# Causal attention over latent keys, then a routed expert feed-forward layer

A Trainium2 kernel in raw Bass, and a series of changes to it. Each change is traced through the code, then its result is given.

`make_timeline` builds one list, `TIMELINE`, and every engine walks it in order and emits its own part of each entry. Eight attention blocks (four 512-token chunks times two groups) run before the experts: TensorE computes scores (`p1`, `p2`) and products (`pv`), ScalarE takes exponentials, and VectorE scales `acc` into `ylat` at `yl`. Each chunk then passes through `post_out`, two normalisations and the routing steps, and the `gu`, `down` and `fin` entries compute the experts and store the output. The names "ln", "misc" and "post" in `TAKES` and `GIVES` keep chains that share a buffer apart in the list. Semaphore counts taken from list positions (`MISC`, `LN`, `NORMED`, `SLOT`) order the engines, and SP and GpSimd issue the DMAs.

## The inputs

The reference program's inputs, by name, type and shape:

~~~text
L0_attn_x: float32 [2, 1024, 128]
L0_attn_wq: float32 [128, 1024]
L0_attn_wk_down: float32 [128, 64]
L0_attn_wv_down: float32 [128, 64]
L0_attn_wk_up: float32 [32, 128]
L0_attn_wv_up: float32 [32, 128]
L0_attn_wo: float32 [1024, 128]
L0_ffn_gate_weight: float32 [32, 128]
L0_ffn_gate_bias: float32 [32]
L0_ffn_w_gate: float32 [32, 128, 64]
L0_ffn_w_up: float32 [32, 128, 64]
L0_ffn_w_down: float32 [32, 64, 128]
L0_ffn_shared_w_gate: float32 [128, 64]
L0_ffn_shared_w_up: float32 [128, 64]
L0_ffn_shared_w_down: float32 [64, 128]
L0_ffn_anchor_w_gate: float32 [16, 128, 32]
L0_ffn_anchor_w_up: float32 [16, 128, 32]
L0_ffn_anchor_w_down: float32 [16, 32, 128]
~~~

## The kernel

This version passes the check below. Parts that the changes do not touch are left out, as marked.

~~~python
from contextlib import ExitStack
import concourse.bass as bass
from concourse import mybir
ACT = mybir.ActivationFunctionType
ALU = mybir.AluOpType
AX = mybir.AxisListType
F32 = mybir.dt.float32
F32R = mybir.dt.float32r
BF16 = mybir.dt.bfloat16
U32 = mybir.dt.uint32
P = 128
B, T, D = 2, 1024, 128
HEADS, GROUPS, HD, LAT = 8, 2, 128, 32
REP = HEADS // GROUPS
CH = 512
TPC = CH // P
CPB = T // CH
NCH = B * CPB
NT = B * T // P
SCALE = HD ** -0.5
EPS = 1e-5
QROWS = 3 * LAT
KROWS = QROWS + 3
MASK = -1e30
E, EI = 32, 64
L, LI = 16, 32
SI = 64
EG, ETOP, GTOP = 4, 6, 2
EPG = E // EG
ET, LT = E * EI // P, L * LI // P
MT = ET + LT + 1
WROWS = 3 * E + L
ROUTED_SCALE, ANCHOR_ALPHA = 0.2, 0.1
BIG = 3.0e38
SENTINEL = 3.2e38
CHUNKS = [(b, c if b == 0 else CPB - 1 - c) for b in range(B) for c in range(CPB)]
CHUNK = [CPB * b + c for b, c in CHUNKS]
BLOCKS = [(b, c, g) for b, c in CHUNKS for g in range(GROUPS)]
NB = len(BLOCKS)
SBANKS = 6
KTBUF = 3
EXP_LAG = 0
TAIL = 4
PV_LAG = 3
PV_STEP = 2
YL_LAG = 1
QRING = 3
MISC_KINDS = ("xT", "kproj", "vproj", "proj", "shift", "rb", "post_out", "post_T", "post_logits", "post_cwT", "fin_T")
ROUTE_STEPS = 9
PACE = 3
QUIET = ("load", "scale", "wsplit", "post_add", "fin_add")
TAKES = {"xn_mom": {"ln"}, "post_out": {"ln", "misc", "post"}, "fin_T": {"ln", "misc"}}
GIVES = {"xT": {"ln"}, "post_nrm": {"misc"}, "post_T": {"ln"}, "post_cwT": {"post"}, "fin_nrm": {"misc"}, "fin_add": {"ln"}}
def make_timeline():
    line = []
    slots = 0
    held = set()
    agenda = []
    def put(ev):
        line.append(ev)
        held.update(TAKES.get(ev[0], ()))
        held.difference_update(GIVES.get(ev[0], ()))
    def chain(*steps):
        agenda.append([slots + steps[0][0], list(steps)])
    def may(ev):
        needs = set(TAKES.get(ev[0], ()))
        if ev[0] in MISC_KINDS:
            needs.add("misc")
        return not needs & held
    def tick(limit=1, tensor=True):
        for c in list(agenda):
            while c[1] and c[0] <= slots and may(c[1][0][1]):
                ev = c[1][0][1]
                loud = ev[0] not in QUIET
                if loud and (limit == 0 or (ev[0] in MISC_KINDS and not tensor)):
                    break
                limit -= loud
                put(ev)
                c[1].pop(0)
                if c[1]:
                    c[0] = slots + c[1][0][0]
            if not c[1]:
                agenda.remove(c)
    def until(ev):
        nonlocal slots
        while ev not in line:
            slots += 1
            tick(2)
    def product():
        ev = pvs.pop(0)[1]
        n, kt, h = ev[1:]
        if n >= 1 and (kt, h) == (0, 0):
            until(("yl", n - 1))
        put(ev)
        if (kt, h) == (block_kts(n) - 1, 1):
            until(("rb", n))
            if n >= GROUPS:
                until(("post_out", n // GROUPS - 1))
            steps = [(YL_LAG, ("yl", n))]
            if BLOCKS[n][2] == GROUPS - 1:
                steps += post(n // GROUPS)
            agenda.insert(0, [slots + steps[0][0], steps])
    def slot(ev):
        nonlocal slots
        pair = ev if ev[0] == "pair" else None
        if pair:
            n = pair[1][1]
            until(("proj", n))
            for c in range(BLOCKS[n][1] + 1):
                until(("kproj", BLOCKS[n][0] * CPB + c))
            for step in pair[1:]:
                put(step)
        else:
            until(("shift", ev[1]))
            put(ev)
        slots += 1
        if pair:
            exps.append([slots + EXP_LAG, pair])
            if pair == p1(n)[-1]:
                scale = [(1, ("scale", n))] if BLOCKS[n][1] else []
                agenda.insert(0, [slots + EXP_LAG, [(0, ("split", n)), (1, ("shift", n)), *scale, (1, ("rs", n)), (2, ("rb", n))]])
        while exps and exps[0][0] <= slots:
            for step in exps.pop(0)[1][1:]:
                put(("exp", *step[1:]))
        if ev[0] == "p2" and ev[3] == 1:
            pvs.extend([slots + PV_LAG + PV_STEP * h, ("pv", ev[1], ev[2], h)] for h in range(2))
        due = bool(pvs) and pvs[0][0] <= slots
        if due:
            product()
        tick(1, not due)
    def post(m):
        return ([(1, ("post_out", m)), (2, ("post_mom", m)), (2, ("post_nrm", m)), (0, ("post_add", m)), (PACE, ("post_mom2", m)),
                 (PACE, ("post_nrm2", m)), (PACE, ("post_T", m)), (PACE, ("post_logits", m))]
                + [(PACE, ("route", m, r)) for r in range(ROUTE_STEPS)] + [(PACE, ("post_cwT", m))])
    def tokens(c):
        return [(1, ("xn_mom", c)), (2, ("xn_nrm", c)), (2, ("xT", c)), (2, ("kproj", c)), (2, ("vproj", c))]
    pvs = []
    exps = []
    def p1(n):
        c = BLOCKS[n][1]
        steps = [("p1", n, i, j, h) for i in range(TPC) for j in range(REP) for h in range(c + 1)]
        return [("pair", *steps[k:k + 2]) for k in range(0, len(steps), 2)]
    for ev in [("xn_mom", 0), ("xn_nrm", 0), ("xT", 0), ("setup_T",), ("kproj", 0), ("setup_am",), ("proj", 0), ("vproj", 0), ("load", 0)]:
        put(ev)
    chain((2, ("proj", 1)))
    chain(*tokens(1))
    chain(*tokens(2), *tokens(3))
    p1s = [ev for n in range(NB) for ev in p1(n)]
    p2s = [[("p2", n, kt, p) for kt in range(block_kts(n)) for p in range(2)] for n in range(NB)]
    done = 0
    def lead(upto):
        nonlocal done
        while done < upto:
            slot(p1s[done])
            done += 1
    lead(len(p1(0)))
    at, mark, goal = 0, 0, len(p1(0))
    for n in range(NB):
        if n in (2, 4):
            which = n // 2 - 1
            chain(*[(2, ("wsplit", which, t)) for t in range(0, MT, 3)], *([(0, ("load", 1))] if which == 0 else []))
        for x, ev in enumerate(p2s[n]):
            left = len(p2s[n]) - x
            if x == 0 and n == 0:
                agenda.insert(0, [slots + 3, [(0, ("proj", 2))]])
            if left == TAIL // 2 and n + 3 < NB:
                agenda.insert(0, [slots, [(0, ("proj", n + 3))]])
            if left == TAIL and n >= 0:
                mark, goal = at, goal + (len(p1(n + 1)) if n + 1 < NB else 0)
            slot(ev)
            at += 1
            step = n if left > TAIL else n + 1
            more = len(p1(step + 1)) if step + 1 < NB else 0
            span = len(p2s[0]) - TAIL if step == 0 else len(p2s[min(step, NB - 1)])
            lead(goal + -(-more * (at - mark) // span))
    while pvs:
        slots += 1
        product()
    while any(c[1][0][1][0] == "yl" for c in agenda):
        slots += 1
        tick()
    for k in range(NCH * MT + 2):
        if k < NCH * MT:
            until(("post_cwT", k // MT))
            put(("gu", k // MT, k % MT))
        if k >= 2:
            m, t = divmod(k - 2, MT)
            put(("down", m, t))
            if t == MT - 1:
                put(("fin_copy", m))
                chain((2, ("fin_T", m)), (3, ("fin_mom", m)), (2, ("fin_nrm", m)), (0, ("fin_add", m)))
        slots += 2
        tick()
    while agenda:
        slots += 1
        tick()
    return line
def block_kts(n):
    return TPC * (BLOCKS[n][1] + 1)
TIMELINE = make_timeline()
SLOT = {ev: u for u, ev in enumerate(e for e in TIMELINE if e[0] in ("p1", "p2"))}
EXP = {("p1" if ev[0] == "exp" else "p2", *ev[1:]): k for k, ev in enumerate(e for e in TIMELINE if e[0] in ("exp", "p2"))}
P1_LAST = {ev[1]: ev for ev in SLOT if ev[0] == "p1"}
def place_scores():
    bank, before, users, at = {}, {}, [0] * SBANKS, 0
    for ev in SLOT:
        width = 2 if ev[0] == "p2" else 1
        assert at % width == 0
        bank[ev] = at
        before[ev] = max(users[at:at + width])
        users[at:at + width] = [EXP[ev] + 1] * width
        at = (at + width) % SBANKS
    return bank, before
BANK, EXPS_BEFORE = place_scores()
MISC = {ev: k for k, ev in enumerate(e for e in TIMELINE if e[0] in MISC_KINDS)}
P1 = {ev: k for k, ev in enumerate(e for e in TIMELINE if e[0] == "p1")}
PV = {ev: k for k, ev in enumerate(e for e in TIMELINE if e[0] == "pv")}
LN = {ev: k for k, ev in enumerate(e for e in TIMELINE if e[0] in ("xn_mom", "post_mom", "post_mom2", "fin_mom"))}
WSPLITS = range(0, MT, 3)
def build(nc, x, wq, wk_down, wv_down, wk_up, wv_up, wo, gate_weight, gate_bias, w_gate, w_up, w_down,
          shared_w_gate, shared_w_up, shared_w_down, anchor_w_gate, anchor_w_up, anchor_w_down, out):
    with ExitStack() as ctx:
        def sb(name, shape, dt=F32):
            return ctx.enter_context(nc.sbuf_tensor(name, shape, dt))
        def sem(name):
            return ctx.enter_context(nc.semaphore(name))
        x_sb = sb("x_sb", [P, NT, D])
        xT_hi = sb("xT_hi", [P, NT * P], F32R)
        xT_lo = sb("xT_lo", [P, NT * P], F32R)
        kst = sb("kst", [P, GROUPS, B * T], F32R)
        qst = sb("qst", [P, QRING, REP, CH], F32R)
        v_sb = sb("v_sb", [P, NT, GROUPS * LAT])
        q_hi = sb("q_hi", [P, CH], F32R)
        q_lo = sb("q_lo", [P, CH], F32R)
        k_hi = sb("k_hi", [GROUPS * LAT, CH], F32R)
        k_lo = sb("k_lo", [GROUPS * LAT, CH], F32R)
        probs = sb("probs", [P, KTBUF, REP, CH])
        ylat = sb("ylat", [P, GROUPS, CH])
        raw = sb("raw", [P, 3 * HEADS * HD])
        w_hi = sb("w_hi", [P, 2, MT, P], F32R)
        w_lo = sb("w_lo", [P, 2, MT, P], F32R)
        wd = sb("wd", [P, MT, D])
        wkv = sb("wkv", [P, P])
        wkv_hi = sb("wkv_hi", [P, P], F32R)
# ... lines 245 to 249 left out
        a_lo = sb("a_lo", [P, HEADS * LAT], F32R)
        m_sb = sb("m_sb", [P, GROUPS, D])
        gwT_hi = sb("gwT_hi", [P, E], F32R)
        gwT_lo = sb("gwT_lo", [P, E], F32R)
# ... lines 254 to 257 left out
        mask2 = sb("mask2", [P, P], BF16)
        sel = sb("sel", [WROWS, MT - 1, P], BF16)
        anchor_lo = sb("anchor_lo", [P, L])
        lower = sb("lower", [P, EG, EG])
        half = sb("half", [P, 1])
        nmax_h = sb("nmax_h", [P, 2, TPC, REP, CPB])
        sums_h = sb("sums_h", [P, 2, TPC, REP, CPB])
        nmax = sb("nmax", [P, TPC, REP])
        scales = sb("scales", [P, TPC, REP, CPB])
        scaled = sb("scaled", [P, TPC, REP, CPB])
        sums = sb("sums", [P, TPC, REP])
        rsum = sb("rsum", [P, TPC, REP])
        rsum_w = sb("rsum_w", [P, TPC, REP, LAT])
        nm_rest = sb("nm_rest", [P, 2, TPC, REP])
        nm3 = sb("nm3", [P, TPC, 3, REP], BF16)
        shift_rows = sb("shift_rows", [3 * REP, 2, CH], F32R)
        rb = sb("rb", [P, 2, CH])
        stats = sb("stats", [P, TPC, 6])
        mv = sb("mv", [P, TPC, 2])
        var_eps = sb("var_eps", [P, TPC])
        rstd = sb("rstd", [P, TPC])
        normed = sb("normed", [P, TPC, D])
        enx = sb("enx", [P, TPC, E])
        score = sb("score", [P, TPC, E])
        biased = sb("biased", [P, TPC, E])
        top_g = sb("top_g", [P, TPC, EG, 8])
        gscore = sb("gscore", [P, TPC, EG])
        above = sb("above", [P, TPC, EG, EG])
        ties = sb("ties", [P, TPC, EG, EG])
        rank = sb("rank", [P, TPC, EG])
        gtake = sb("gtake", [P, TPC, EG])
        gout = sb("gout", [P, TPC, EG])
        cand = sb("cand", [P, TPC, E + 2])
        cand_rep = sb("cand_rep", [P, TPC, E + 2])
        top8 = sb("top8", [P, TPC, 8])
        top_at = sb("top_at", [P, TPC, 8], U32)
        best = sb("best", [P, TPC])
        wsum = sb("wsum", [P, TPC])
        cw = sb("cw", [P, 2, TPC, E])
        dist = sb("dist", [P, 2, TPC, L])
        weights = sb("weights", [P, TPC, WROWS], BF16)
        cwT = sb("cwT", [WROWS, NCH, CH], BF16)
        moe = probs[:].rearrange("p a j n -> p (a j) n")
        oT = moe[:, 6, :]
        y_out = moe[:, 8:10, :].rearrange("p r (t d) -> p r t d", d=D)
        wq_sb = raw[:, 0:HEADS * HD]
        wo_sb = raw[:, HEADS * HD:2 * HEADS * HD].rearrange("p (h d) -> p h d", d=D)
        wqT = raw[:, 2 * HEADS * HD:3 * HEADS * HD].rearrange("p (h d) -> p h d", d=D)
        w_raw = raw[:, 0:MT * P].rearrange("p (t c) -> p t c", c=P)
        ps = ctx.enter_context(nc.psum_tensor("ps", [P, 6, CH], F32))
        acc = ctx.enter_context(nc.psum_tensor("acc", [P, CH], F32))
        misc = ctx.enter_context(nc.psum_tensor("misc", [P, CH], F32))
        misc_bf = misc[:].bitcast(BF16)
        def keys_of(ev):
            _, n, i, j, h = ev
            return CH if h < BLOCKS[n][1] else P * (i + 1)
        x_in = [sem(f"x_in{c}") for c in range(NCH)]
        kv_w_in = sem("kv_w_in")
        up_w_in = sem("up_w_in")
        attn_w_in = sem("attn_w_in")
        bias_in = sem("bias_in")
        gu_w_in = sem("gu_w_in")
        down_w_in = sem("down_w_in")
        consts = sem("consts")
        var_ready = sem("var_ready")
        rstd_ready = sem("rstd_ready")
        normed_ready = sem("normed_ready")
        wT_full = sem("wT_full")
        wqT_ready = sem("wqT_ready")
# ... lines 327 to 335 left out
        k_in = [sem(f"k_in{c}") for c in range(NCH)]
        q_in = [sem(f"q_in{r}") for r in range(QRING)]
        shift_in = [sem(f"shift_in{r}") for r in range(QRING)]
        slot_full = sem("slot_full")
        slot_free = sem("slot_free")
# ... lines 341 to 344 left out
        rsum_ready = sem("rsum_ready")
        shift_ready = sem("shift_ready")
        pv_done = sem("pv_done")
        ylat_ready = sem("ylat_ready")
# ... lines 349 to 362 left out
        HILO = {ev: k for k, ev in enumerate(e for e in TIMELINE if e[0] in ("xT", "kproj", "proj", "post_T"))}
# ... lines 364 to 367 left out
        def _(sp):
            def load_inner(experts, anchors, shared):
                sp.dma_start(w_raw[:, 0:ET, :].rearrange("p t (e i) -> p (t e) i", i=EI), experts.rearrange("e d i -> d e i")).then_inc(gu_w_in, 16)
                sp.dma_start(w_raw[:, ET:ET + LT, :].rearrange("p t (e i) -> p (t e) i", i=LI), anchors.rearrange("e d i -> d e i")).then_inc(gu_w_in, 16)
                for r in range(2):
                    sp.dma_start(w_raw[:, MT - 1, SI * r:SI * r + SI], shared).then_inc(gu_w_in, 16)
            for c in range(NCH):
                if c == 1:
                    sp.dma_start(wkv[:, 0:GROUPS * LAT], wk_down).then_inc(kv_w_in, 16)
                    sp.dma_start(wkv[:, GROUPS * LAT:], wv_down).then_inc(kv_w_in, 16)
                    sp.dma_start(small[:, 0, :], wk_up).then_inc(up_w_in, 16)
                    sp.dma_start(small[:, 1, :], wv_up).then_inc(up_w_in, 16)
                    sp.dma_start(small[:, 2, :], gate_weight).then_inc(up_w_in, 16)
                    sp.dma_start(wq_sb, wq).then_inc(attn_w_in, 16)
                    sp.dma_start(wo_sb, wo.rearrange("(h p) d -> p h d", p=P)).then_inc(attn_w_in, 16)
                sp.dma_start(x_sb[:, TPC * c:TPC * c + TPC, :], x_rows[:, TPC * c:TPC * c + TPC, :]).then_inc(x_in[c], 16)
            sp.dma_start(bias[:], gate_bias.partition_broadcast(P)).then_inc(bias_in, 16)
            sp.dma_start(wd[:, 0:ET, :], w_down.rearrange("e i d -> (e i) d").rearrange("(t p) d -> p t d", p=P)).then_inc(down_w_in, 16)
            sp.dma_start(wd[:, ET:ET + LT, :], anchor_w_down.rearrange("e i d -> (e i) d").rearrange("(t p) d -> p t d", p=P)).then_inc(down_w_in, 16)
            sp.dma_start(wd[0:SI, MT - 1, :], shared_w_down).then_inc(down_w_in, 16)
            for ev in TIMELINE:
                kind = ev[0]
                if ev == ("load", 0):
                    sp.wait_ge(setup_done, 1)
                    load_inner(w_gate, anchor_w_gate, shared_w_gate)
                elif ev == ("load", 1):
                    sp.wait_ge(split_done, len(WSPLITS))
                    load_inner(w_up, anchor_w_up, shared_w_up)
                elif kind == "kproj":
                    c = ev[1]
                    sp.wait_ge(lo_ready, HILO[ev] + 1)
                    for g in range(GROUPS):
                        rows = slice(LAT * g, LAT * g + LAT)
                        for r, part in enumerate((k_hi, k_lo, k_hi)):
                            sp.dma_start(kst[LAT * r:LAT * r + LAT, g, CH * c:CH * c + CH].bitcast(F32), part[rows, :].bitcast(F32)).then_inc(k_in[c], 16)
                elif kind == "proj":
                    n = ev[1]
                    sp.wait_ge(lo_ready, HILO[ev] + 1)
                    if n >= QRING:
                        last = n - QRING
                        sp.wait_ge(slot_full, SLOT["p2", last, block_kts(last) - 1, 1] + 1)
                    for r, part in enumerate((q_hi, q_hi, q_lo)):
                        for j in range(REP):
                            sp.dma_start(qst[LAT * r:LAT * r + LAT, n % QRING, j, :].bitcast(F32), part[LAT * j:LAT * j + LAT, :].bitcast(F32)).then_inc(q_in[n % QRING], 16)
                elif kind == "fin_add":
                    m = ev[1]
                    sp.wait_ge(y_ready, m + 1)
                    sp.dma_start(out_rows[:, TPC * CHUNK[m]:TPC * CHUNK[m] + TPC, :], y_out[:, m % 2]).then_inc(y_stored[m % 2], 16)
            for r in range(2):
                sp.wait_ge(y_stored[r], 16 * (NCH // 2))
        @block.gpsimd
        def _(pool):
            links = [0]
            def link(ins):
                links[0] += 1
                ins.then_inc(pool_link, 1)
                pool.wait_ge(pool_link, links[0])
            link(nc.gpsimd.memset(ident[:], 0.0))
            nc.gpsimd.affine_select(out=ident[:], in_=ident[:], compare_op=ALU.not_equal, fill=1.0, base=0,
                                    pattern=[[-1, P]], channel_multiplier=1).then_inc(consts, 1)
            nc.gpsimd.memset(half[:], -0.5).then_inc(consts, 1)
            def rstd_of(ev):
                pool.wait_ge(var_ready, LN[ev] + 1)
                link(nc.gpsimd.tensor_scalar(var_eps[:], mv[:, :, 1], EPS, None, ALU.add))
                nc.gpsimd.tensor_tensor(rstd[:], var_eps[:], half[:].to_broadcast([P, TPC]), ALU.pow).then_inc(rstd_ready, 1)
            pool.wait_ge(consts, 2)
            rstd_of(("xn_mom", 0))
            link(nc.gpsimd.memset(ident_bf[:], 0.0))
            nc.gpsimd.affine_select(out=ident_bf[:], in_=ident_bf[:], compare_op=ALU.not_equal, fill=1.0, base=0,
# ... lines 437 to 441 left out
            nc.gpsimd.affine_select(out=mask2[:], in_=mask2[:], compare_op=ALU.is_ge, fill=MASK, base=0,
                                    pattern=[[1, P]], channel_multiplier=-1).then_inc(consts, 1)
            pool.wait_ge(consts, 5)
            nc.gpsimd.memset(kst[QROWS:KROWS, :, :].bitcast(F32), 1.0).then_inc(consts, 1)
            pool.wait_ge(consts, 6)
            rstd_of(("xn_mom", 1))
            link(nc.gpsimd.memset(sel[:], 0.0))
            for part in range(3):
                v = sel[:, 0:ET, :].rearrange("p t (e i) -> p t e i", e=2)
                link(nc.gpsimd.affine_select(out=v, in_=v, compare_op=ALU.not_equal, fill=1.0, base=-E * part,
                                             pattern=[[-2, ET], [-1, 2], [0, EI]], channel_multiplier=1))
            v = sel[:, ET:ET + LT, :].rearrange("p t (e i) -> p t e i", e=P // LI)
            nc.gpsimd.affine_select(out=v, in_=v, compare_op=ALU.not_equal, fill=1.0, base=-3 * E,
                                    pattern=[[-(P // LI), LT], [-1, P // LI], [0, LI]], channel_multiplier=1).then_inc(consts, 1)
            nc.gpsimd.iota(anchor_lo[:], pattern=[[E // L, L]], base=0, channel_multiplier=0,
                           allow_small_or_imprecise_dtypes=True).then_inc(consts, 1)
            link(nc.gpsimd.memset(lower[:], 0.0))
            nc.gpsimd.affine_select(out=lower[:], in_=lower[:], compare_op=ALU.is_ge, fill=1.0, base=0,
                                    pattern=[[-1, EG], [1, EG]], channel_multiplier=0).then_inc(consts, 1)
            nc.gpsimd.memset(cand[:, :, E:E + 2], SENTINEL).then_inc(consts, 1)
            pool.wait_ge(down_w_in, 48)
            nc.gpsimd.tensor_scalar(wd[:, ET:ET + LT, :], wd[:, ET:ET + LT, :], ANCHOR_ALPHA, None, ALU.mult).then_inc(anchors_scaled, 1)
            for ev in TIMELINE:
                kind = ev[0]
                if ev in LN and ev not in (("xn_mom", 0), ("xn_mom", 1)):
                    rstd_of(ev)
                elif kind == "shift":
                    n = ev[1]
                    pool.wait_ge(shift_ready, n + 1)
                    for r in range(3):
                        pool.dma_start(qst[QROWS + r:QROWS + r + 1, n % QRING, :, :].bitcast(F32), shift_rows[REP * r:REP * r + REP, n % 2, :].bitcast(F32)).then_inc(shift_in[n % QRING], 16)
                elif kind == "post_add":
                    m = ev[1]
                    rows = x_sb[:, TPC * CHUNK[m]:TPC * CHUNK[m] + TPC, :]
                    pool.wait_ge(normed_ready, NORMED["post_nrm", m] + 1)
                    nc.gpsimd.tensor_tensor(rows, rows, normed[:], ALU.add).then_inc(resid_ready, 1)
                elif kind == "fin_add":
                    m = ev[1]
                    pool.wait_ge(normed_ready, NORMED["fin_nrm", m] + 1)
                    if m >= 2:
                        pool.wait_ge(y_stored[m % 2], 16 * (m // 2))
                    nc.gpsimd.tensor_tensor(y_out[:, m % 2], x_sb[:, TPC * CHUNK[m]:TPC * CHUNK[m] + TPC, :], normed[:], ALU.add).then_inc(y_ready, 1)
                elif kind == "wsplit":
                    _, a, t = ev
                    if t == 0:
                        pool.wait_ge(gu_w_in, 16 * 4 * (a + 1))
                    ts = slice(t, min(MT, t + 3))
                    link(nc.gpsimd.tensor_copy(w_hi[:, a, ts, :], w_raw[:, ts, :]))
                    nc.gpsimd.tensor_tensor(w_lo[:, a, ts, :], w_raw[:, ts, :], w_hi[:, a, ts, :].bitcast(F32), ALU.subtract).then_inc(split_done, 1)
        CONSTS = 10
        @block.scalar
        def _(act):
            def evacuate_hi(ev, dst, src):
                act.wait_ge(misc_full, MISC[ev] + 1)
                nc.scalar.activation(dst, src, ACT.Copy).then_inc(hi_ready, 1)
            for ev in TIMELINE:
# ... lines 498 to 504 left out
                elif kind == "kproj":
                    c = ev[1]
                    if c >= 1:
                        act.wait_ge(k_in[c - 1], 16 * 3 * GROUPS)
                    evacuate_hi(ev, k_hi[:], misc[0:GROUPS * LAT, :])
                elif kind == "proj":
                    n = ev[1]
                    if n >= 1:
                        act.wait_ge(q_in[(n - 1) % QRING], 16 * 3 * REP * ((n - 1) // QRING + 1))
                    evacuate_hi(ev, q_hi[:], misc[:])
                elif kind == "exp":
# ... lines 516 to 536 left out
                elif kind == "gu":
# ... lines 538 to 541 left out
                    if k == 0:
                        act.wait_ge(pv_done, len(PV))
                    nc.scalar.activation(moe[0:rows, k % 2, :], ps[0:rows, 3 * (k % 2), :], ACT.Silu).then_inc(silu_ready, 1)
                elif kind == "fin_copy":
                    m = ev[1]
                    act.wait_ge(down_done, MT * (m + 1))
                    if m >= 1:
                        act.wait_ge(misc_full, MISC["fin_T", m - 1] + 1)
                    nc.scalar.activation(oT, acc[:], ACT.Copy).then_inc(oT_ready, 1)
        @block.vector
        def _(dve):
            links = [0]
            def link(ins):
                links[0] += 1
                ins.then_inc(vec_link, 1)
                dve.wait_ge(vec_link, links[0])
            def moments(src):
                for t in range(TPC):
                    last = nc.vector.bn_stats(stats[:, t, :], src[:, t, :])
                link(last)
                for t in range(TPC):
                    last = nc.vector.bn_aggr(mv[:, t, :], stats[:, t, :])
                last.then_inc(var_ready, 1)
# ... lines 565 to 581 left out
            def evacuate_lo(ev, dst, src, hi):
                dve.wait_ge(misc_full, MISC[ev] + 1)
                dve.wait_ge(hi_ready, HILO[ev] + 1)
                nc.vector.tensor_tensor(dst, src, hi.bitcast(F32), ALU.subtract).then_inc(lo_ready, 1)
            def halves(dst_hi, dst_lo, src):
                link(nc.vector.tensor_copy(dst_hi, src))
                return nc.vector.tensor_tensor(dst_lo, src, dst_hi.bitcast(F32), ALU.subtract)
            for ev in TIMELINE:
# ... lines 590 to 603 left out
                elif kind == "setup_am":
# ... lines 605 to 609 left out
                    dve.wait_ge(am_full, 2)
                    nc.vector.tensor_copy(m_sb[:].rearrange("p g d -> p (g d)"), ps[:, 4, 0:GROUPS * D]).then_inc(setup_done, 1)
                elif kind == "xT":
                    c = ev[1]
# ... lines 614 to 620 left out
                elif kind == "vproj":
                    c = ev[1]
                    dve.wait_ge(misc_full, MISC[ev] + 1)
                    nc.vector.tensor_copy(v_sb[:, TPC * c:TPC * c + TPC, :].rearrange("p t l -> p (t l)"),
                                          misc[:, 0:TPC * GROUPS * LAT]).then_inc(misc_free, 1)
                elif kind == "p1":
                    _, n, i, j, h = ev
# ... lines 628 to 630 left out
                elif kind == "split":
# ... lines 632 to 639 left out
                    if n >= 1:
                        dve.wait_ge(misc_full, MISC["shift", n - 1] + 1)
                    for part in range(3):
                        ins = nc.vector.tensor_copy(nm3[:, :, part, :], left)
# ... lines 644 to 649 left out
                elif kind == "shift":
                    n = ev[1]
                    dve.wait_ge(misc_full, MISC[ev] + 1)
                    if n >= 2:
                        dve.wait_ge(shift_in[(n - 2) % QRING], 48 * ((n - 2) // QRING + 1))
                    nc.vector.tensor_copy(shift_rows[:, n % 2, :], misc[0:3 * REP, :]).then_inc(shift_ready, 1)
                elif kind == "rs":
                    n = ev[1]
# ... lines 658 to 665 left out
                    if n >= 1:
                        dve.wait_ge(misc_full, MISC["rb", n - 1] + 1)
                    nc.vector.tensor_copy(rsum_w[:], rsum[:].unsqueeze(3).to_broadcast([P, TPC, REP, LAT])).then_inc(rsum_ready, 1)
                elif kind == "rb":
                    n = ev[1]
# ... lines 671 to 674 left out
                elif kind == "yl":
# ... lines 676 to 679 left out
                    if n >= GROUPS:
                        dve.wait_ge(misc_full, MISC["post_out", n // GROUPS - 1] + 1)
                    nc.vector.tensor_tensor(ylat[:, g, :], acc[:], rb[:, n % 2, :], ALU.mult).then_inc(ylat_ready, 1)
                elif kind == "post_mom":
                    m = ev[1]
                    dve.wait_ge(misc_full, MISC["post_out", m] + 1)
                    moments(misc[:].rearrange("p (t d) -> p t d", d=D))
                elif kind == "post_nrm":
# ... lines 688 to 768 left out
                elif kind == "gu":
# ... lines 770 to 776 left out
                    if t == MT - 1:
                        nc.vector.tensor_tensor(moe[0:rows, 4 + k % 2, :], moe[0:rows, k % 2, :], ps[0:rows, bank + 1, :], ALU.mult).then_inc(h_ready, 1)
                    else:
                        link(nc.vector.tensor_tensor(moe[:, 2 + k % 2, :], moe[:, k % 2, :], ps[:, bank + 1, :], ALU.mult))
                        nc.vector.tensor_tensor(moe[:, 4 + k % 2, :], moe[:, 2 + k % 2, :], ps[:, bank + 2, :], ALU.mult).then_inc(h_ready, 1)
                elif kind == "fin_mom":
                    m = ev[1]
# ... lines 784 to 789 left out
        def _(pe):
            def misc_turn(ev):
# ... lines 792 to 797 left out
                elif before[0] == "shift":
                    pe.wait_ge(shift_ready, before[1] + 1)
                elif before[0] == "post_logits":
                    pe.wait_ge(logits_read, before[1] + 1)
# ... lines 802 to 807 left out
            def three(dst, lhs, rhs):
                nc.tensor.matmul(dst, lhs[0], rhs[0], start=True, stop=False)
                nc.tensor.matmul(dst, lhs[0], rhs[1], start=False, stop=False)
                return nc.tensor.matmul(dst, lhs[1], rhs[0], start=False, stop=True)
            for ev in TIMELINE:
# ... lines 813 to 867 left out
                elif kind == "p1":
                    _, n, i, j, h = ev
                    b, c, g = BLOCKS[n]
                    if (i, j, h) == (0, 0, 0):
                        pe.wait_ge(q_in[n % QRING], 16 * 3 * REP * (n // QRING + 1))
                        for cc in range(c + 1):
                            pe.wait_ge(k_in[CPB * b + cc], 16 * 3 * GROUPS)
                        pe.wait_ge(consts, 6)
                    if EXPS_BEFORE[ev]:
# ... lines 877 to 898 left out
                elif kind == "p2":
# ... lines 900 to 904 left out
                    if (kt, p) == (0, 0):
                        pe.wait_ge(shift_in[n % QRING], 48 * (n // QRING + 1))
                    pe.wait_ge(slot_free, EXPS_BEFORE[ev])
                    at = T * b + P * kt
# ... lines 909 to 931 left out
                elif kind == "post_out":
                    m = ev[1]
                    misc_turn(ev)
                    pe.wait_ge(ylat_ready, GROUPS * (m + 1))
                    for t in range(TPC):
                        for g in range(GROUPS):
# ... lines 938 to 954 left out
                elif kind == "gu":
# ... lines 956 to 959 left out
                    if k == 0:
                        pe.wait_ge(split_done, 2 * len(WSPLITS))
                        pe.wait_ge(slot_free, len(SLOT))
                    if t == 0:
# ... lines 964 to 972 left out
                elif kind == "down":
# ... lines 974 to 980 left out
                    if t == 0 and m >= 1:
                        pe.wait_ge(oT_ready, m)
                    nc.tensor.matmul(acc[:], wd[0:rows, t, :], moe[0:rows, 4 + k % 2, :], start=(t == 0), stop=(t == MT - 1)).then_inc(down_done, 1)
                elif kind == "fin_T":
                    m = ev[1]
# ... lines 986 to 990 left out
MISC_ORDER = sorted(MISC, key=MISC.get)
FREED = {ev: k for k, ev in enumerate(e for e in MISC_ORDER if e[0] in ("vproj", "rb"))}
SCALED = {ev: k for k, ev in enumerate(e for e in TIMELINE if e[0] == "scale")}
NORMED_ORDER = [e for e in TIMELINE if e[0] in ("xn_nrm", "post_nrm", "post_nrm2", "fin_nrm")]
NORMED = {ev: k for k, ev in enumerate(NORMED_ORDER)}
_NAMES = ["attn_x", "attn_wq", "attn_wk_down", "attn_wv_down", "attn_wk_up", "attn_wv_up", "attn_wo", "ffn_gate_weight", "ffn_gate_bias",
          "ffn_w_gate", "ffn_w_up", "ffn_w_down", "ffn_shared_w_gate", "ffn_shared_w_up", "ffn_shared_w_down", "ffn_anchor_w_gate",
          "ffn_anchor_w_up", "ffn_anchor_w_down"]
def kernel(**inputs):
# ... lines 1000 to 1004 left out
    for name in _NAMES:
        a = np.ascontiguousarray(inputs[f"L0_{name}"])
        arrays[f"in_{name}"] = a
        args.append(nc.dram_tensor(f"in_{name}", a.shape, mybir.dt.from_np(a.dtype), kind="ExternalInput").ap())
    args.append(nc.dram_tensor("result", (B, T, D), F32, kind="ExternalOutput").ap())
# ... lines 1010 to 1013 left out
~~~

## The check

Each version is built for the chip and then run in the instruction-level simulator with its race detector on. The run must end, and the outputs must be finite and agree with the reference within bounds. A version can fail by a data race (a PSUM bank conflict among them), a semaphore race, a deadlock, NaN or inf, wrong values, a read of memory that it has not written, or a refusal by the build. The simulator fills memory that was never written with NaN and refuses most reads of bytes that still belong to an earlier tile.

## Change 1, to the kernel above

~~~diff
--- before.py
+++ after.py
@@ -47,7 +47,7 @@
 QRING = 3
 MISC_KINDS = ("xT", "kproj", "vproj", "proj", "shift", "rb", "post_out", "post_T", "post_logits", "post_cwT", "fin_T")
 ROUTE_STEPS = 9
-PACE = 3
+PACE = 2
 QUIET = ("load", "scale", "wsplit", "post_add", "fin_add")
 TAKES = {"xn_mom": {"ln"}, "post_out": {"ln", "misc", "post"}, "fin_T": {"ln", "misc"}}
 GIVES = {"xT": {"ln"}, "post_nrm": {"misc"}, "post_T": {"ln"}, "post_cwT": {"post"}, "fin_nrm": {"misc"}, "fin_add": {"ln"}}
@@ -94,8 +94,6 @@
         put(ev)
         if (kt, h) == (block_kts(n) - 1, 1):
             until(("rb", n))
-            if n >= GROUPS:
-                until(("post_out", n // GROUPS - 1))
             steps = [(YL_LAG, ("yl", n))]
             if BLOCKS[n][2] == GROUPS - 1:
                 steps += post(n // GROUPS)
@@ -162,7 +160,7 @@
         for x, ev in enumerate(p2s[n]):
             left = len(p2s[n]) - x
             if x == 0 and n == 0:
-                agenda.insert(0, [slots + 3, [(0, ("proj", 2))]])
+                agenda.insert(0, [slots, [(0, ("proj", 2))]])
             if left == TAIL // 2 and n + 3 < NB:
                 agenda.insert(0, [slots, [(0, ("proj", n + 3))]])
             if left == TAIL and n >= 0:
@@ -409,6 +407,11 @@
                     for r, part in enumerate((q_hi, q_hi, q_lo)):
                         for j in range(REP):
                             sp.dma_start(qst[LAT * r:LAT * r + LAT, n % QRING, j, :].bitcast(F32), part[LAT * j:LAT * j + LAT, :].bitcast(F32)).then_inc(q_in[n % QRING], 16)
+                elif kind == "shift":
+                    n = ev[1]
+                    sp.wait_ge(shift_ready, n + 1)
+                    for r in range(3):
+                        sp.dma_start(qst[QROWS + r:QROWS + r + 1, n % QRING, :, :].bitcast(F32), shift_rows[REP * r:REP * r + REP, n % 2, :].bitcast(F32)).then_inc(shift_in[n % QRING], 16)
                 elif kind == "fin_add":
                     m = ev[1]
                     sp.wait_ge(y_ready, m + 1)
@@ -465,11 +468,6 @@
                 kind = ev[0]
                 if ev in LN and ev not in (("xn_mom", 0), ("xn_mom", 1)):
                     rstd_of(ev)
-                elif kind == "shift":
-                    n = ev[1]
-                    pool.wait_ge(shift_ready, n + 1)
-                    for r in range(3):
-                        pool.dma_start(qst[QROWS + r:QROWS + r + 1, n % QRING, :, :].bitcast(F32), shift_rows[REP * r:REP * r + REP, n % 2, :].bitcast(F32)).then_inc(shift_in[n % QRING], 16)
                 elif kind == "post_add":
                     m = ev[1]
                     rows = x_sb[:, TPC * CHUNK[m]:TPC * CHUNK[m] + TPC, :]
~~~

The change lowers `PACE` to 2, drops the `until` on `post_out` in `product`, queues `("proj", 2)` three slots earlier and issues the `shift` DMAs from SP. Two things are to be checked: whether each `yl` follows, in the timeline, the `post_out` whose `misc_full` it awaits, and whether SP's in-order waits on `shift_ready`, `lo_ready` and `slot_full` form no cycle with the other engines.

With `PACE = 2`, counting `slots` puts `post_out` 0, 1 and 2 at 60, 124 and 181. `post_cwT` 1 at 159 has given "post" back before `post_out` 2 falls due at 180. The entries that wait on them are `yl` 2 and 3 at 90 and 122, `yl` 4 and 5 at 154 and 179, and `yl` 6 and 7 at 193 and 201. Each `yl` therefore waits on an earlier entry without the `until`.

On SP, `shift` n waits for `shift_ready` and `proj` n for `lo_ready`, both raised by VectorE at the same entry. One wait points forward: `proj` n from 3 on waits for `slot_full` of the last `p2` of block n - 3. That `proj` is queued at `left == TAIL // 2` and lands between that block's last two `p2`. No `shift` lies between them. TensorE waits on `shift_in` only at `(kt, p) == (0, 0)` and on `q_in` and `k_in` only at `(i, j, h) == (0, 0, 0)`, all already passed there.

So TensorE reaches the last `p2` without anything queued behind `proj` on SP. `proj` 2 is below `QRING` and takes no `slot_full` wait.

Verdict: it passes the check.

Result: the version passed the check.

## Change 2, on top of change 1

~~~diff
--- before.py
+++ after.py
@@ -47,7 +47,7 @@
 QRING = 3
 MISC_KINDS = ("xT", "kproj", "vproj", "proj", "shift", "rb", "post_out", "post_T", "post_logits", "post_cwT", "fin_T")
 ROUTE_STEPS = 9
-PACE = 2
+PACE = 3
 QUIET = ("load", "scale", "wsplit", "post_add", "fin_add")
 TAKES = {"xn_mom": {"ln"}, "post_out": {"ln", "misc", "post"}, "fin_T": {"ln", "misc"}}
 GIVES = {"xT": {"ln"}, "post_nrm": {"misc"}, "post_T": {"ln"}, "post_cwT": {"post"}, "fin_nrm": {"misc"}, "fin_add": {"ln"}}
@@ -94,6 +94,8 @@
         put(ev)
         if (kt, h) == (block_kts(n) - 1, 1):
             until(("rb", n))
+            if n >= GROUPS:
+                until(("post_out", n // GROUPS - 1))
             steps = [(YL_LAG, ("yl", n))]
             if BLOCKS[n][2] == GROUPS - 1:
                 steps += post(n // GROUPS)
@@ -297,7 +299,7 @@
         cwT = sb("cwT", [WROWS, NCH, CH], BF16)
         moe = probs[:].rearrange("p a j n -> p (a j) n")
         oT = moe[:, 6, :]
-        y_out = moe[:, 8:10, :].rearrange("p r (t d) -> p r t d", d=D)
+        y_out = ylat[:].rearrange("p r (t d) -> p r t d", d=D)
         wq_sb = raw[:, 0:HEADS * HD]
         wo_sb = raw[:, HEADS * HD:2 * HEADS * HD].rearrange("p (h d) -> p h d", d=D)
         wqT = raw[:, 2 * HEADS * HD:3 * HEADS * HD].rearrange("p (h d) -> p h d", d=D)
~~~

The change sets `PACE` back to 3, restores the `until` on `post_out` in `product` and lays `y_out` over `ylat`. Two things are to be checked: whether the last `post_out` has finished reading `ylat` before the first `fin_add` writes `y_out`, and whether the `shift` DMAs on SP still reach their place in the queue without a wait cycle under this timeline.

`fin_add` 0 writes `y_out[:, 0]`, now `ylat[:, 0, :]`, where `yl` 6 left its result for `post_out` 3. `post_out` 2 goes in at `slots` = 185. In the `gu` loop a tick comes every two slots, so steps spaced by 3 advance by 4: `post_T` 2 is at 207, the last `route` of chunk 2 at 247, and `post_cwT` 2 falls due for the tick at 251. `fin_copy` 0 comes at 245 and `fin_T` 0 at 249, taking "ln" and "misc". `fin_nrm` 0 and `fin_add` 0 follow at 255, `post_cwT` 2 at 257, and `post_out` 3, which needs "post", at 259.

`fin_add` 0 needs `normed_ready` at 11, which counts neither `post_nrm` 3 nor `post_nrm2` 3. `post_out` 3 needs `ylat_ready` at 8, raised by `yl` 7, and `fin_add` raises only `y_ready`, for which TensorE does not wait.

The `shift` DMAs are in order: SP's one forward wait, `slot_full` at `proj`, spans only the last `p2` of an older block, with no `shift` between. The overlay fails: TensorE's read of `ylat` is unordered against GpSimd's earlier write.

Verdict: it fails with a data race.

Result: the version failed with a data race.

~~~text
RaceCondition: Single-core race (core 0)
READ(ylat) without proper synchronization with prior op WRITE(ylat) which is Pool instruction #79, but this READ is only synchronized with Pool instructions through #78.
Prior Instruction I-404 :  PL TensorTensor wait:S[normed_ready]>=11 out=[dt.float32@ylat_set:[[1024, 128], [1, 512]]] in=[dt.float32@x_sb_set:[[2048, 128], [1, 512]], dt.float32@normed_set:[[512, 128], [1, 512]]] op=AluOpType.add  update:S[y_ready]++1
Current Instruction I-5225 :  PE Matmult wait:S[ylat_ready]>=8 out=[dt.float32@misc_set:[[512, 128], [1, 128]]] in=[dt.float32@m_sb_set:[[256, 128], [1, 128]], dt.float32@ylat_set:[[1024, 128], [1, 128]]] start_tensor_calc=True stop_tensor_calc=False tile_size=(128, 128) tile_position=(0, 0) 
~~~

## Change 3, on top of change 1

~~~diff
--- before.py
+++ after.py
@@ -297,7 +297,7 @@
         cwT = sb("cwT", [WROWS, NCH, CH], BF16)
         moe = probs[:].rearrange("p a j n -> p (a j) n")
         oT = moe[:, 6, :]
-        y_out = moe[:, 8:10, :].rearrange("p r (t d) -> p r t d", d=D)
+        y_out = ylat[:].rearrange("p r (t d) -> p r t d", d=D)
         wq_sb = raw[:, 0:HEADS * HD]
         wo_sb = raw[:, HEADS * HD:2 * HEADS * HD].rearrange("p (h d) -> p h d", d=D)
         wqT = raw[:, 2 * HEADS * HD:3 * HEADS * HD].rearrange("p (h d) -> p h d", d=D)
@@ -407,11 +407,6 @@
                     for r, part in enumerate((q_hi, q_hi, q_lo)):
                         for j in range(REP):
                             sp.dma_start(qst[LAT * r:LAT * r + LAT, n % QRING, j, :].bitcast(F32), part[LAT * j:LAT * j + LAT, :].bitcast(F32)).then_inc(q_in[n % QRING], 16)
-                elif kind == "shift":
-                    n = ev[1]
-                    sp.wait_ge(shift_ready, n + 1)
-                    for r in range(3):
-                        sp.dma_start(qst[QROWS + r:QROWS + r + 1, n % QRING, :, :].bitcast(F32), shift_rows[REP * r:REP * r + REP, n % 2, :].bitcast(F32)).then_inc(shift_in[n % QRING], 16)
                 elif kind == "fin_add":
                     m = ev[1]
                     sp.wait_ge(y_ready, m + 1)
@@ -468,6 +463,11 @@
                 kind = ev[0]
                 if ev in LN and ev not in (("xn_mom", 0), ("xn_mom", 1)):
                     rstd_of(ev)
+                elif kind == "shift":
+                    n = ev[1]
+                    pool.wait_ge(shift_ready, n + 1)
+                    for r in range(3):
+                        pool.dma_start(qst[QROWS + r:QROWS + r + 1, n % QRING, :, :].bitcast(F32), shift_rows[REP * r:REP * r + REP, n % 2, :].bitcast(F32)).then_inc(shift_in[n % QRING], 16)
                 elif kind == "post_add":
                     m = ev[1]
                     rows = x_sb[:, TPC * CHUNK[m]:TPC * CHUNK[m] + TPC, :]
~~~

The change lays `y_out` over `ylat` and issues the `shift` DMAs from GpSimd again instead of SP. Two things are to be checked: whether every `yl` write and `post_out` read of `ylat` is ordered before the `fin_add` that writes `y_out`, and whether GpSimd's in-order waits on `shift_ready`, `var_ready` and `gu_w_in` can all be met in the timeline order.

With `PACE = 2`, `post_out` 2 is at `slots` = 181, `post_cwT` 2 at 225 and `post_out` 3 at 227. `fin_copy` 0 stands at 245, so no `fin` step precedes 247. On GpSimd `rstd_of(ev)` for `post_mom` 3 comes before `fin_add` 0 and waits for `var_ready` at 11. VectorE raises that count at the end of `moments`, after `dve.wait_ge(misc_full, MISC["post_out", m] + 1)` with m = 3. `post_out` 3 itself waits for `ylat_ready` at 8, all eight `yl` writes. TensorE's matmuls complete in program order, so the earlier `post_out` reads are covered too. Every access to `ylat` for attention precedes the first write of `y_out`.

None of GpSimd's waits points forward in the list. `shift` n waits for `shift_ready` at n + 1, raised by VectorE at that entry. `rstd_of` waits for `var_ready` of its own entry. `wsplit` waits for `gu_w_in` at 64 and 128: `load` 0 is among the first entries, and `load` 1 follows the seventh `wsplit` of the first set, which satisfies SP's `split_done` wait of 7, and precedes the second set. GpSimd's waits can all be met in order.

Verdict: it passes the check.

Result: the version passed the check.

## Change 4, to the kernel above

~~~diff
--- before.py
+++ after.py
@@ -47,7 +47,7 @@
 QRING = 3
 MISC_KINDS = ("xT", "kproj", "vproj", "proj", "shift", "rb", "post_out", "post_T", "post_logits", "post_cwT", "fin_T")
 ROUTE_STEPS = 9
-PACE = 3
+PACE = 4
 QUIET = ("load", "scale", "wsplit", "post_add", "fin_add")
 TAKES = {"xn_mom": {"ln"}, "post_out": {"ln", "misc", "post"}, "fin_T": {"ln", "misc"}}
 GIVES = {"xT": {"ln"}, "post_nrm": {"misc"}, "post_T": {"ln"}, "post_cwT": {"post"}, "fin_nrm": {"misc"}, "fin_add": {"ln"}}
~~~

The change raises `PACE` from 3 to 4, which spaces the steps of each `post` chain further apart in the timeline. Two things are to be checked: whether each `post_out` still precedes the `yl` that waits for it and can get its `ln`, `misc` and `post` holds, and whether the waits on `misc_full` and `normed_ready` still match the order in which the buffers are reused.

`post_out` 0 and 1 go in at `slots` = 60 and 130, before `yl` 2 at 90 and `yl` 4 at 154. `post_out` 2 falls due at 180, but chunk 1 still holds "post". At the last `pv` of block 6, at 191, `product` runs `until(("post_out", n // GROUPS - 1))`. Its ticks place the last two `route` steps of chunk 1 at 193 and 197, `post_cwT` 1 at 201 and `post_out` 2 at 202. "ln" and "misc" are free by then, and the chain holding `post_out` 3 is not yet queued. `yl` 6 follows at 204, so its wait points back.

`MISC`, `NORMED` and `LN` are numbered from the finished `TIMELINE`, so each count matches the new order. "ln" is held from `post_out` to `post_T` and from `fin_T` to `fin_add`, which keeps two chains out of `normed`. "misc" works the same way: `fin_T` 0 takes it at 260, `post_cwT` 2 waits for `fin_nrm` 0 at 266 and goes in at 268, and `post_out` 3 at 270. `fin_add` 0 at 266 writes row 8 of `moe`, apart from `ylat`, which `post_out` 3 reads.

Verdict: it passes the check.

Result: the version passed the check.

## Change 5, to the kernel above

~~~diff
--- before.py
+++ after.py
@@ -409,6 +409,11 @@
                     for r, part in enumerate((q_hi, q_hi, q_lo)):
                         for j in range(REP):
                             sp.dma_start(qst[LAT * r:LAT * r + LAT, n % QRING, j, :].bitcast(F32), part[LAT * j:LAT * j + LAT, :].bitcast(F32)).then_inc(q_in[n % QRING], 16)
+                elif kind == "shift":
+                    n = ev[1]
+                    sp.wait_ge(shift_ready, n + 1)
+                    for r in range(3):
+                        sp.dma_start(qst[QROWS + r:QROWS + r + 1, n % QRING, :, :].bitcast(F32), shift_rows[REP * r:REP * r + REP, n % 2, :].bitcast(F32)).then_inc(shift_in[n % QRING], 16)
                 elif kind == "fin_add":
                     m = ev[1]
                     sp.wait_ge(y_ready, m + 1)
@@ -465,11 +470,6 @@
                 kind = ev[0]
                 if ev in LN and ev not in (("xn_mom", 0), ("xn_mom", 1)):
                     rstd_of(ev)
-                elif kind == "shift":
-                    n = ev[1]
-                    pool.wait_ge(shift_ready, n + 1)
-                    for r in range(3):
-                        pool.dma_start(qst[QROWS + r:QROWS + r + 1, n % QRING, :, :].bitcast(F32), shift_rows[REP * r:REP * r + REP, n % 2, :].bitcast(F32)).then_inc(shift_in[n % QRING], 16)
                 elif kind == "post_add":
                     m = ev[1]
                     rows = x_sb[:, TPC * CHUNK[m]:TPC * CHUNK[m] + TPC, :]
~~~

The change moves the three `shift` DMAs of each block, with their wait on `shift_ready`, from the GpSimd queue to the SP queue. Two things are to be checked: whether SP's in-order waits on `shift_ready`, `slot_full`, `lo_ready` and `split_done` form no cycle, and whether the `p2` reads of a `qst` slot end before the DMAs overwrite its rows from `QROWS` on.

All queues walk `TIMELINE` in order. SP's wait at `shift` n is `shift_ready` at n + 1, raised by VectorE at the same entry. `lo_ready` at `kproj` and `proj` is raised likewise, and `load` 1 waits for `split_done` at 7, after the seven `wsplit` entries of the first set. Only `proj` n from 3 on looks ahead, to `slot_full` of the last `p2` of block n - 3. That `proj` lies between that block's last two `p2`, with no `shift` between. TensorE's waits on `shift_in` and `q_in` stand only at a block's first `p2` and first `p1`, already passed there. No cycle forms.

`p1` pairs of block n run `until(("proj", n))` before the chain with `shift` n is queued, so `proj` n precedes `shift` n on SP. Its `slot_full` wait covers the last `p2` reading slot `n % QRING`. The Trainium skill's TensorE page states that matmuls complete in program order, so all reads of block n - 3 have ended. Three DMAs add 48 to `shift_in[n % QRING]`. The next user of that semaphore, block n + 3, starts only after these were counted in full, so 48 means that this block's rows have landed.

Verdict: it passes the check.

Result: the version passed the check.

## Change 6, to the kernel above

~~~diff
--- before.py
+++ after.py
@@ -94,8 +94,6 @@
         put(ev)
         if (kt, h) == (block_kts(n) - 1, 1):
             until(("rb", n))
-            if n >= GROUPS:
-                until(("post_out", n // GROUPS - 1))
             steps = [(YL_LAG, ("yl", n))]
             if BLOCKS[n][2] == GROUPS - 1:
                 steps += post(n // GROUPS)
~~~

The change removes from `product` the `until` that places `post_out` of the previous chunk before the steps holding `yl` are queued. Two things are to be checked: whether that `post_out` still precedes, in the timeline, the `yl` that waits on its `misc_full`, and whether VectorE waiting at `yl` never holds back work that TensorE needs to reach that `post_out`.

With `PACE = 3`, `post_out` 0 is placed at `slots` = 60 and `post_out` 1 at 124, ahead of `yl` 2 at 90 and `yl` 4 at 154. For chunk 2, `yl` 5 stands at 179 and `post_cwT` 1 at 181 gives "post" back. `shift` 7 takes the tick at 183, and `post_out` 2 goes in at 185. The last `pv` of block 6 reaches `product` at 191, and `yl` 6 is placed at 193. At every point where the `until` stood, its event was already in `line`, so the list keeps its order and each `yl` waits on an earlier entry.

At `yl` 6 VectorE waits for the `misc_full` count of `post_out` 2. TensorE meets `post_out` 2 before the first `pv` of block 7 and there waits for `ylat_ready` at GROUPS * 3 = 6. The sixth increment belongs to `yl` 5 at 179, which VectorE has issued ahead of `yl` 6. So nothing that VectorE holds back behind `yl` 6 feeds `post_out` 2, and the wait ends when those matmuls complete.

Verdict: it passes the check.

Result: the version passed the check.

## Change 7, on top of change 6

~~~diff
--- before.py
+++ after.py
@@ -47,7 +47,7 @@
 QRING = 3
 MISC_KINDS = ("xT", "kproj", "vproj", "proj", "shift", "rb", "post_out", "post_T", "post_logits", "post_cwT", "fin_T")
 ROUTE_STEPS = 9
-PACE = 3
+PACE = 4
 QUIET = ("load", "scale", "wsplit", "post_add", "fin_add")
 TAKES = {"xn_mom": {"ln"}, "post_out": {"ln", "misc", "post"}, "fin_T": {"ln", "misc"}}
 GIVES = {"xT": {"ln"}, "post_nrm": {"misc"}, "post_T": {"ln"}, "post_cwT": {"post"}, "fin_nrm": {"misc"}, "fin_add": {"ln"}}
~~~

The change raises `PACE` from 3 to 4 in the version whose `product` has no `until` on `post_out`. Two things are to be checked: whether each `post_out` gets its `post` hold early enough to precede the `yl` that waits on its `misc_full`, and whether `normed`, `misc` and the routing buffers are still reused in the order that their semaphores count.

With `PACE = 4`, `post_out` 1 goes in at `slots` = 130. Delays by `shift`, `rb` and `proj` entries leave two `route` steps of chunk 1 to place after 191, where `product` handles the last `pv` of block 6. Nothing there waits for `post_out` 2, which still lacks "post", so `yl` 6 goes in at 193. `post_cwT` 1 follows only at 207. By then the chain of `yl` 7 and `post_out` 3 has been put in front by `agenda.insert(0, ...)` at 200. `post_out` 3 takes "post" at 209, and `post_out` 2 comes after `post_cwT` 3.

`MISC` and `NORMED` number this list as it stands. 36 projection, `shift` and `rb` users, twelve of posts 0, 1 and 3, and `fin_T` 0 precede `post_out` 2, so `yl` 6 waits for `misc_full` at 50.

The circle closes. VectorE stops at `yl` 6 with `ylat_ready` at 6. TensorE gets no further than the first `pv` of block 7, which stands before `post_out` 2 in the list and waits for `ylat_ready` at 7. `post_out` 2 is never issued and `misc_full` never reaches 50. GpSimd waits on `var_ready` for `post_mom` 3, which stands behind `yl` 6.

Verdict: it deadlocks.

Result: the version deadlocked.

~~~text
DeadlockException: Deadlock detected!
simulate(): machine quiescent with 23 timeline(s) still parked — deadlock:
  core 0 I-1158: parked on SemWait { wait: SyncWait { sync_type: semaphore, id: 135, ant_name: Some("slot_full"), wait_mode: sem_ge_imm, wait_value: Some(287), wait_reg: None }, receive_overhead_ns: 4 }
  core 0 I-215: parked on SemWait { wait: SyncWait { sync_type: semaphore, id: 155, ant_name: Some("y_ready"), wait_mode: sem_ge_imm, wait_value: Some(1), wait_reg: None }, receive_overhead_ns: 0 }
  core 0 I-2332: parked on SemWait { wait: SyncWait { sync_type: semaphore, id: 121, ant_name: Some("misc_full"), wait_mode: sem_ge_imm, wait_value: Some(50), wait_reg: None }, receive_overhead_ns: 7 }
[cut]
~~~
